# A change to a kernel

A Trainium2 kernel in raw Bass. Each change is traced through the code before it is run; then its result is given, and at the end why.

## The inputs

The reference program's inputs, by name, type and shape:

~~~text
L0_attn_x: float32 [8, 512, 256]
L0_attn_Wq: float32 [256, 1024]
L0_attn_Wk: float32 [256, 1024]
L0_attn_Wv: float32 [256, 1024]
L0_attn_Wb: float32 [256, 8]
L0_attn_Wa: float32 [256, 8]
L0_attn_A_log: float32 [8]
L0_attn_dt_bias: float32 [8]
L0_attn_Wg: float32 [256, 1024]
L0_attn_o_norm_w: float32 [128]
L0_attn_Wo: float32 [1024, 256]
L0_attn_W_fc: float32 [256, 1024]
L0_attn_W_proj: float32 [1024, 256]
L0_ffn_gate_W: float32 [8, 256]
L0_ffn_W_gate: float32 [8, 1024, 256]
L0_ffn_W_up: float32 [8, 1024, 256]
L0_ffn_W_down: float32 [8, 256, 1024]
~~~

## The kernel

This version passes the check below. Parts that the changes do not touch are left out, as marked.

~~~python
from contextlib import ExitStack
import numpy as np
import concourse.bass as bass
from concourse import mybir
F32 = mybir.dt.float32
F32R = mybir.dt.float32r
I32 = mybir.dt.int32
ALU = mybir.AluOpType
ACT = mybir.ActivationFunctionType
X = mybir.AxisListType.X
P = 128
BATCH, SEQ, D = 8, 512, 256
# ... lines 13 to 18 stand in the diff
TOKENS = BATCH * SEQ
HD = H * DK
G = 2
HG = H // G
GW = HG * DK
L0, LEVELS = 4, 7
FB = F // P
WCOLS = 3 * KD * F
ROWS = 256
RB = ROWS // P
ETILES = (TOKENS * TOPK + E * (ROWS - 1)) // ROWS
MAXT = TOKENS // ROWS
BIG, SMALL = 15, 9
BROWS = 2 * ROWS
SLOTS = BIG + SMALL
BB = BROWS // P
XPARTS = 4
LN_EPS, RMS_EPS = 1e-5, 1e-6
DEAD = 110.0
ROUND = 1.5 * 2 ** 23
EXP_ZERO = -87.33654
ROOT_MAGIC = 1597463007.0
NBETA, GAM, GTOT, MEAN = (8 * n for n in range(4))
RINV = MEAN + 1
NSC = MEAN + 2
# ... lines 44 to 50 left out
class Chain:
    def __init__(self, eng, sem, base=0):
        self.eng, self.sem, self.base, self.n = eng, sem, base, 0
    def link(self, ins):
        self.n += 1
        ins.then_inc(self.sem, 1)
        self.eng.wait_ge(self.sem, self.base + self.n)
# ... lines 58 to 64 left out
def program(nc, x, Wq, Wk, Wv, Wb, Wa, A_log, dt_bias, Wg, o_norm_w, Wo, W_fc, W_proj,
            gate_W, W_gate, W_up, W_down, out):
    x_tiles = x.rearrange("b (c p) d -> (b c) p d", p=P)
    out_tiles = out.rearrange("b (c p) d -> (b c) p d", p=P)
    hT_d = nc.dram_tensor("hT_d", [TILES, P, D], F32)
# ... lines 70 to 79 stand in the diff
        def sem(name):
            return ctx.enter_context(nc.semaphore(name))
# ... lines 82 to 86 left out
        tile_iota = sb("tile_iota", [1, ETILES])
# ... lines 88 to 94 left out
        dec = sb("dec", [P, TILES, NSC])
# ... lines 96 to 106 left out
        mrow_v = sb("mrow_v", [P, 2])
        mrow_r = sb("mrow_r", [P, 2])
# ... lines 109 to 120 stand in the diff
        def at(name, shape):
            return attention.enter_context(nc.sbuf_tensor(name, shape, F32))
        lead = at("lead", [P, 4 * HD])
        aP = at("aP", [P, 2, H, 2, P])
        weights = at("weights", [P, 5 * KD * HD])
        wvg_hi, wvg_lo = (at(n, [P, 2, KD, HD]) for n in ("wvg_hi", "wvg_lo"))
        hT_hi, hT_lo = (at(n, [P, KD, P]) for n in ("hT_hi", "hT_lo"))
        x4 = at("x4", [P, HD])
# ... lines 129 to 132 left out
        x2, m_s, mT, x1, xf, xfT = (at(n, [P, D]) for n in ("x2", "m_s", "mT", "x1", "xf", "xfT"))
        q_s, k_s = (at(n, [P, HD]) for n in ("q_s", "k_s"))
# ... lines 135 to 155 left out
        psF = [ctx.enter_context(nc.psum_tensor(f"ps_front{n}", [P, GW], F32)) for n in range(2)]
        psB = [ctx.enter_context(nc.psum_tensor(f"ps_back{n}", [P, GW], F32)) for n in range(2)]
# ... lines 158 to 188 left out
        x1_stored, xf_stored = sem("x1_stored"), sem("xf_stored")
# ... lines 190 to 219 left out
        TE = TILES * E
        z_b, az_b, tt_b, s_b, s2_b, p_b, den_b = (V3(a[:, 0:TE]) for a in (xi, yi, ti, r_s, u_s, qsg, o_s))
        al1, al2, e1, e2 = (oT[:, n * H:(n + 1) * H] for n in range(4))
        sd, se, pi = V3(xi[:, 0:TE]), V3(yi[:, 0:TE]), V3(pi_t[:, :])
# ... lines 224 to 228 left out
        need3 = hid[:, 3 * TE:3 * TE + E * MAXT].rearrange("p (e n) -> p e n", e=E)
        need = [r_s[:, 136 + 8 * n:144 + 8 * n] for n in range(4)]
        posk = r_s[:, 256:256 + TILES * TOPK].rearrange("p (t k) -> p t k", k=TOPK)
        tef, tef2, tef3 = (r_s[0:1, 640 + 40 * n:640 + 40 * n + ETILES] for n in range(3))
        pairs_odd, cums = r_s[:, 768:784].rearrange("p (a e) -> p a e", a=2), [r_s[:, 784 + 16 * n:800 + 16 * n].rearrange("p (a e) -> p a e", a=2) for n in range(2)]
        odd_base = r_s[:, 816:817]
        PAIRS_B = CHUNKS * TOPK
        pos_col, pos_lane = (r_s[:, n:n + TILES * TOPK] for n in (448, 512))
        lane_hot = [a[:, :].rearrange("p (n l) -> p n l", n=PAIRS_B) for a in (kd0, vb)]
# ... lines 238 to 251 stand in the diff
        wt_banks = (psI[0][0], psI[0][1], psI[1][0])
        wnat_loaded = [sem("wnat_loaded0"), sem("wnat_loaded1")]
# ... lines 254 to 256 left out
        w_hi, w_lo = ([sb(f"w_{n}{p}", [P, 3, KD * F]) for p in range(2)] for n in ("hi", "lo"))
        eh_hi, eh_lo = (sb(f"eh_{n}", [P, FB, BROWS]) for n in ("hi", "lo"))
# ... lines 259 to 266 stand in the diff
        PIECES = 3 * QUARTERS
        PIECES_AT = {BROWS: [[m] for m in range(FB)], ROWS: [[0], [1], [2], [], [3], [4], [5], []]}
# ... lines 269 to 273 left out
        xT_filled, xT_hi_ready, xT_ready = sem("xT_filled"), sem("xT_hi_ready"), sem("xT_ready")
        gu_filled = [sem(f"gu_filled{n}") for n in range(NSLOT)]
        sact_ready = [sem(f"sact_ready{n}") for n in range(NSLOT)]
        eh_ready = [sem(f"eh_ready{n}") for n in range(NSLOT)]
# ... lines 278 to 290 stand in the diff
        ND_GLOG, ND_DEC = 23, 38
        alphaT = o_s[:, 0:2 * P].rearrange("p (n t) -> p n t", n=2)
        SK_D, SK_A, SK_P = 10, 4, 3
        def dve_decays(dve):
            V = nc.vector
            ch = Chain(dve, dec_dve)
            dve.wait_ge(ba_ready, BATCH + 2)
# ... lines 298 to 335 left out
            V.memset(dec[:, 0:TILES:CHUNKS, GAM:GTOT + H], 0.0).then_inc(dec_dve, 1)
        def act_decays_in(act):
            A = nc.scalar.activation
# ... lines 339 to 343 left out
        def act_decays_out(act):
            A = nc.scalar.activation
# ... lines 346 to 359 left out
        def dve_late(dve):
# ... lines 361 to 415 left out
            ch.link(V.tensor_scalar(need[1], pairs_odd[:, 0, :], float(BROWS), None, ALU.mult))
            ch.link(V.tensor_scalar(need[2], b[:, 0, :], float(BROWS), None, ALU.mult))
            ch.link(V.tensor_scalar(need[3], b[:, 1, :], odd_base, float(ROWS), ALU.add, ALU.mult))
# ... lines 419 to 422 left out
            ch.link(V.tensor_tensor(posf, posf, over_tiles(need[2]), ALU.add))
            ch.link(V.tensor_tensor(posf, posf, sd, ALU.add))
# ... lines 425 to 431 stand in the diff
            for n, t in ((0, tef), (1, tef2)):
                ch.link(V.tensor_tensor(te3, tile_iota[:, :].unsqueeze(2).to_broadcast([1, ETILES, E]), ends[0:1, n, :].unsqueeze(1).to_broadcast([1, ETILES, E]), ALU.is_ge))
                ch.link(V.tensor_reduce(t, te3, X, ALU.add))
            ch.link(V.tensor_scalar(tef3, tile_iota[:, :], ends[0:1, 0, E - 1:E], None, ALU.is_lt))
# ... lines 436 to 438 left out
            ch.link(V.tensor_scalar(tef, tef, float(E - 1), None, ALU.min))
# ... lines 440 to 445 left out
            dve.wait_ge(tables_made, 2)
            def hots(b, p, first):
                if not first:
                    dve.wait_ge(pairs_used, b - 1)
                pairs = bass.ds(b * PAIRS_B, PAIRS_B)
                repeated = lambda a: a.unsqueeze(1).to_broadcast([P, PAIRS_B, a.shape[1]])
                ch = Chain(dve, pairs_dve, b)
                V.tensor_tensor(lane_hot[p], repeated(numbers), per_head(pos_lane[:, pairs], P), ALU.is_equal)
                ch.link(V.tensor_tensor(col_hot[p], repeated(numbers[:, 0:ETILES * RB]), per_head(pos_col[:, pairs], ETILES * RB), ALU.is_equal))
                V.tensor_tensor(col_hot[p], col_hot[p], per_head(tokens[:, pairs], ETILES * RB), ALU.mult).then_inc(pairs_ready, 1)
            for p in range(2):
                hots(p, p, True)
            with dve.Fori(1, BATCH // 2) as i:
# ... lines 459 to 465 stand in the diff
                V.tensor_tensor(piece(w_lo[p], m).bitcast(F32R), piece(w_raw, m), piece(w_hi[p], m), ALU.subtract).then_inc(split[n], 1)
            def rows_T(j, p, rows):
                for k in range(KD):
                    dve.wait_ge(xT_hi_ready, KD * j + k + 1)
                    V.tensor_tensor(xT_lo[p][:, k, 0:rows].bitcast(F32R), psF[k][:, 0:rows], xT_hi[p][:, k, 0:rows], ALU.subtract).then_inc(xT_ready, 1)
            def low_h(j, rows, fb):
# ... lines 472 to 478 stand in the diff
                    dve.wait_ge(eh_split[s], n + 1)
                    V.tensor_tensor(eh[:, s, 0:rows], sact[:, s, 0:rows], psG[2 * s + 1][:, 0:rows], ALU.mult).then_inc(eh_ready[s], 1)
                    if fb > 0:
                        low_h(j, rows, fb - 1)
                    if after:
                        for m in PIECES_AT[rows][fb]:
                            low(m, j + 1, 1 - p)
                low_h(j, rows, FB - 1)
                if after:
# ... lines 488 to 526 stand in the diff
            def quarter(n, p, i):
                act.wait_ge(wst_stored[p], 48 * i + 48)
                for w in range(3):
                    act.wait_ge(wt_filled, 3 * n + w + 1)
                    A(wst[:, p, w], wt_banks[w][:, :], ACT.Copy).then_inc(wst_ready, 1)
            def sinkhorn(r, prepare):
                act.wait_ge(sk_dve, SK_D * r + 2)
                A(se, sd, ACT.Exp).then_inc(sk_act, 1)
                act.wait_ge(sk_dve, SK_D * r + 3)
                A(rowl, rows_, ACT.Ln).then_inc(sk_act, 1)
# ... lines 537 to 539 left out
                A(se, sd, ACT.Exp).then_inc(sk_act, 1)
                act.wait_ge(sk_pe, SK_P * r + 3)
                A(coll, psB[0][:, 0:E], ACT.Ln).then_inc(sk_act, 1)
                if prepare:
                    quarter(2 * r + 1, 1, r)
            with act.Fori(0, QN // 2) as r:
                sinkhorn(r, True)
            with act.Fori(QN // 2, ROUNDS) as r:
# ... lines 548 to 553 stand in the diff
                    A(xT_hi[p][:, k, 0:rows].bitcast(F32R), psF[k][:, 0:rows], ACT.Copy).then_inc(xT_hi_ready, 1)
            def high(m, j, p):
                n = m // QUARTERS
                act.wait_ge(expert_loaded[n], 16 * j + 16)
                A(piece(w_hi[p], m).bitcast(F32R), piece(w_raw, m), ACT.Copy).then_inc(hi_ready[n], 1)
            def high_h(j, rows, fb):
# ... lines 560 to 566 stand in the diff
                    act.wait_ge(gu_filled[s], n + 1)
                    A(sact[:, s, 0:rows], psG[2 * s][:, 0:rows], ACT.Silu).then_inc(sact_ready[s], 1)
                    if fb > 0:
                        high_h(j, rows, fb - 1)
                    if after:
                        for m in PIECES_AT[rows][fb]:
                            high(m, j + 1, 1 - p)
                high_h(j, rows, FB - 1)
                if after:
# ... lines 576 to 601 stand in the diff
            return ins
        def pe_late(pe):
            MM = nc.tensor.matmul
# ... lines 605 to 613 left out
            def sinkhorn(r, prepare):
# ... lines 615 to 617 left out
                nc.tensor.transpose(psF[0][0:E, 0:P], colm, ident[:, :]).then_inc(sk_pe, 1)
                pe.wait_ge(sk_dve, SK_D * r + 7)
                MM(psF[1][:, 0:E], ones[0:E, :], cdiag, start=True, stop=True).then_inc(sk_pe, 1)
                pe.wait_ge(sk_dve, SK_D * r + 9)
                MM(psB[0][:, 0:E], ones[:, :], cols_, start=True, stop=True).then_inc(sk_pe, 1)
# ... lines 623 to 631 left out
            def pairs(b, p, first=False, last=False):
                pe.wait_ge(pairs_ready, b + 1)
                for n in range(PAIRS_B):
                    ins = MM(psB[1][:, 0:ETILES * RB], lane_hot[p][:, n, :], col_hot[p][:, n, :], start=first and n == 0, stop=last and n == PAIRS_B - 1)
                ins.then_inc(pairs_used, 1)
# ... lines 637 to 641 left out
            def rows_T(j, p, rows, gathers):
                pe.wait_ge(xrow_loaded[p], 16 * gathers)
                pe.wait_ge(xT_ready, KD * j + 1)
                for k in range(KD):
                    for r in range(rows // P):
                        last = nc.tensor.transpose(psF[k][:, r * P:(r + 1) * P], xrow[p][:, r, k * P:(k + 1) * P], ident[:, :])
                    last.then_inc(xT_filled, 1)
            def slot(j, p, rows, big, after, gathers=None):
                pe.wait_ge(xT_ready, KD * j + KD + 1)
                for w in range(2):
                    pe.wait_ge(split[w], QUARTERS * (j + 1))
                for fb in range(FB):
                    s, n = fb % NSLOT, FB // NSLOT * j + fb // NSLOT
                    pe.wait_ge(eh_ready[s], n + 1)
                    for w in range(2):
                        for k in range(KD):
                            c = k * F + fb * P
                            last = exact(MM, psG[2 * s + w][:, 0:rows], [a[p][:, w, c:c + P] for a in (w_hi, w_lo)],
                                         [a[p][:, k, 0:rows] for a in (xT_hi, xT_lo)], k == 0, k == KD - 1)
                    last.then_inc(gu_filled[s], 1)
                if after:
                    rows_T(j + 1, 1 - p, after, gathers)
                pe.wait_ge(split[2], QUARTERS * (j + 1))
                for r in range(rows // P):
                    if r % RB == 0:
                        pe.wait_ge(y_evac[r // RB], (big if r else j) + 1)
                    for fb in range(FB):
                        if r == 0:
                            s, n = fb % NSLOT, FB // NSLOT * j + fb // NSLOT
                            pe.wait_ge(eh_split[s], n + 2)
                        last = exact(MM, psB[r // RB][:, r % RB * D:(r % RB + 1) * D], [a[:, fb, r * P:(r + 1) * P] for a in (eh_hi, eh_lo)],
                                     [a[p][:, 2, fb * D:(fb + 1) * D] for a in (w_hi, w_lo)], fb == 0, fb == FB - 1)
                    if r % RB == RB - 1:
                        last.then_inc(y_filled[r // RB], 1)
            pe.wait_ge(te_ready, 1)
            rows_T(0, 0, BROWS, BB)
            with pe.Fori(0, SMALL) as i:
                slot(2 * i, 0, BROWS, i, ROWS, RB * i + RB)
                slot(2 * i + 1, 1, ROWS, None, BROWS, BB * i + 2 * BB)
            with pe.Fori(SMALL, SLOTS // 2 - 1) as i:
                slot(2 * i, 0, BROWS, 2 * i - SMALL, BROWS, BB * i + BB + SMALL * (RB - BB))
                slot(2 * i + 1, 1, BROWS, 2 * i + 1 - SMALL, BROWS, BB * i + 2 * BB)
            slot(SLOTS - 2, 0, BROWS, BIG - 2, BROWS, BB * (SLOTS // 2) + SMALL * (RB - BB))
            slot(SLOTS - 1, 1, BROWS, BIG - 1, None)
        def pool_late(pool):
            for s in eh_ready:
                pool.sem_inc(s, 1)
# ... lines 689 to 731 stand in the diff
                    sp.wait_ge(wt_filled, 3 * n - 3)
                    sp.sem_inc(sp_turn, 1)
                e, r0 = n // CHUNKS, n % CHUNKS * (F // CHUNKS)
                for w, W in enumerate((W_gate, W_up)):
                    sp.dma_start(wnat[:, p, w].rearrange("p (f d) -> p f d", f=2), W[e][bass.ds(r0, 2 * P)].rearrange("(f p) d -> p f d", p=P)).then_inc(wnat_loaded[p], 16)
                sp.dma_start(wnat[:, p, 2].rearrange("p (k f) -> p k f", k=KD), W_down[e][:, bass.ds(r0, 2 * P)].rearrange("(k p) f -> p k f", p=P)).then_inc(wnat_loaded[p], 16)
            def store_quarter(n, p):
                sp.wait_ge(wst_ready, 3 * n + 6)
                sp.sem_inc(sp_turn, 1)
# ... lines 741 to 744 left out
                sp.dma_start(wts_d[e][:, bass.ds(2 * KD * F + c * 2 * D, 2 * D)], wst[:, p, 2]).then_inc(wst_stored[p], 16)
# ... lines 746 to 754 left out
            def load_weights(j, unit, first=False):
                e = sp.value_load(te_i[0:1, bass.ds(unit, 1)] if not isinstance(unit, int) else te_i[0:1, unit:unit + 1], min_val=0, max_val=E - 1)
                for n in range(3):
                    if not first:
                        sp.wait_ge(split[n], QUARTERS * j)
                        sp.sem_inc(sp_turn, 1)
                    sp.dma_start(w_raw[:, n], wts_d[bass.ds(e, 1), :, n * KD * F:(n + 1) * KD * F].rearrange("a p n -> p (a n)")).then_inc(expert_loaded[n], 16)
            sp.wait_ge(te_ready, 1)
            load_weights(0, 0, True)
            load_weights(1, 2 * BIG)
            with sp.Fori(1, SMALL) as i:
                load_weights(2 * i, 2 * i)
                load_weights(2 * i + 1, i + 2 * BIG)
# ... lines 768 to 788 stand in the diff
            sp.dma_start(wba[:, :, 0:H], Wb.rearrange("(k p) n -> p k n", p=P)).then_inc(wba_loaded, 16)
            sp.dma_start(wba[:, :, H:2 * H], Wa.rearrange("(k p) n -> p k n", p=P)).then_inc(wba_loaded, 16)
# ... lines 791 to 800 left out
            with sp.Fori(0, BATCH // NB) as i:
                for p in range(NB):
                    b = NB * i + p
                    sp.wait_ge(pre_hT, 2 * b + 2)
                    sp.sem_inc(sp_turn, 1)
                    sp.dma_start(hT_d[bass.ds(CHUNKS * b, CHUNKS)].rearrange("c p (k n) -> p c k n", k=KD), hTb[p]).then_inc(hT_stored[p], 16)
            for p in range(NB):
                sp.wait_ge(hT_stored[p], 16 * (BATCH // NB) + 16)
# ... lines 809 to 814 left out
            def blocks_to_lanes(f, q):
                for n in (2, 3):
                    sp.wait_ge(front_evac[n % 2], f_evac(f, FU_KKQ + n))
                    sp.sem_inc(sp_turn, 1)
# ... lines 819 to 822 left out
                sp.sem_inc(sp_turn, 1)
                sp.dma_start(lane_l[:, 0:W16 * W16], lt_d[:, :]).then_inc(lt_loaded, 16)
            def lanes_to_blocks(f):
                sp.wait_ge(xy_ready, f + 1)
                sp.sem_inc(sp_turn, 1)
                sp.dma_start(xy_d[:, :, :], lane_x[:, :, 0:W16 * W16]).then_inc(xy_stored, 16)
                sp.wait_ge(xy_stored, 16 * f + 16)
                sp.sem_inc(sp_turn, 1)
                if not (isinstance(f, int) and f == 0):
                    for g in range(G):
                        sp.wait_ge(x_ready[g], 2 * f - 1)
                        sp.sem_inc(sp_turn, 1)
                    sp.wait_ge(xcopied, f)
                    sp.sem_inc(sp_turn, 1)
                for b in range(NB16):
                    c = slice(W16 * b, W16 * (b + 1))
                    sp.dma_start(x4[c, :].rearrange("p (h n) -> p h n", h=H)[:, :, c],
                                 xy_d[H * b:H * (b + 1), 0, :].rearrange("h (i n) -> i h n", i=W16)).then_inc(x4_loaded, 16)
# ... lines 841 to 850 stand in the diff
                    sp.wait_ge(front_filled[1], f_filled(t, FU_G + 1))
                    sp.sem_inc(sp_turn, 1)
                    load_hT(t + 2, p)
                    sp.wait_ge(d_ready, f + 1)
                    sp.sem_inc(sp_turn, 1)
# ... lines 856 to 871 left out
            sp.sem_inc(sp_turn, 1)
# ... lines 873 to 888 left out
            sp.wait_ge(x1_stored, 16 * TILES + 16)
            sp.wait_ge(xf_stored, 16 * TILES + 16)
            sp_late(sp)
        @block.gpsimd
        def _(pool):
            pool.memset(ones[:, :], 1.0).then_inc(consts, 1)
            pool.memset(state[:, :], 0.0).then_inc(consts, 1)
            pool.iota(iota_i[:, 0, :], pattern=[[0, P]], base=0, channel_multiplier=1).then_inc(consts, 1)
            pool.iota(iota_i[:, 1, :], pattern=[[1, P]], base=0, channel_multiplier=0).then_inc(consts, 1)
            pool.iota(tile_iota[:, :], pattern=[[1, ETILES]], base=0, channel_multiplier=0, allow_small_or_imprecise_dtypes=True).then_inc(consts, 1)
            pool.iota(thresholds[:, :], pattern=[[ROWS, MAXT]], base=0, channel_multiplier=0, allow_small_or_imprecise_dtypes=True).then_inc(consts, 1)
            pool.iota(rank_w[:, :], pattern=[[-1, E]], base=E, channel_multiplier=0, allow_small_or_imprecise_dtypes=True).then_inc(consts, 1)
            pool.wait_ge(consts, 7)
            pool.affine_select(out=incl[:, :], in_=ones[:, :], compare_op=ALU.is_ge, fill=0.0, base=0,
                               pattern=[[1, P]], channel_multiplier=-1).then_inc(consts, 1)
            pool.affine_select(out=upper[:, :], in_=ones[:, :], compare_op=ALU.is_gt, fill=0.0, base=0,
                               pattern=[[1, P]], channel_multiplier=-1).then_inc(consts, 1)
            pool.affine_select(out=lower, in_=ones[:, :], compare_op=ALU.is_gt, fill=0.0, base=0,
                               pattern=[[-1, P]], channel_multiplier=1).then_inc(consts, 1)
            pool.affine_select(out=ident[:, :], in_=ones[:, :], compare_op=ALU.is_equal, fill=0.0, base=0,
                               pattern=[[1, P]], channel_multiplier=-1).then_inc(consts, 1)
# ... lines 910 to 934 left out
            def link(ins, chain, n):
                ins.then_inc(chain, 1)
                pool.wait_ge(chain, n)
                pool.sem_inc(pool_turn, 1)
            def first_root(v, r, chain, n):
                link(pool.tensor_scalar(r.bitcast(I32), v.bitcast(I32), -0.5, ROOT_MAGIC, ALU.mult, ALU.add), chain, n)
            def roots(v, r, a, chain, n, ready):
                first_root(v, r, chain, n + 1)
                for k in range(3):
# ... lines 944 to 947 left out
                    last = pool.tensor_tensor(r, a, r, ALU.mult)
# ... lines 949 to 1040 left out
        def _(act):
            A = nc.scalar.activation
# ... lines 1043 to 1209 left out
        def _(dve):
# ... lines 1211 to 1216 left out
            for l in range(3):
                ins = V.scalar_tensor_tensor(wide[:, l, :], xor, float(1 << L0 + l), lower, ALU.is_ge, ALU.mult)
            ch.link(ins)
            for l in range(2):
                ins = V.tensor_tensor(left(level_mask[:, l, :], L0 + l, 1), left(wide[:, l, :], L0 + l), left(wide[:, l + 1, :], L0 + l), ALU.subtract)
# ... lines 1222 to 1228 left out
            for n in range(XPARTS):
                dve.wait_ge(x_loaded[n], 16)
                with dve.Fori(n * BATCH // XPARTS, (n + 1) * BATCH // XPARTS) as b:
                    ch = Chain(dve, pre_dve, 3 * b)
                    for c in range(CHUNKS):
                        ins = V.bn_stats(pbst4[:, c, :], x_all[:, bass.ds(CHUNKS * b + c, 1), :].rearrange("p t d -> p (t d)"))
                    ch.link(ins)
                    dve.sem_inc(dve_turn, 1)
                    for c in range(CHUNKS):
                        ins = V.bn_aggr(pmv4[:, c, :], pbst4[:, c, :])
# ... lines 1239 to 1251 left out
            with dve.Fori(0, BATCH // 2) as i:
                for p in range(2):
# ... lines 1254 to 1257 left out
                    for c in range(CHUNKS):
                        ins = V.tensor_scalar(hb[p][:, c, :], x_all[:, bass.ds(CHUNKS * b + c, 1), :].rearrange("p t d -> p (t d)"), pmean4[:, c:c + 1], phs4[:, c:c + 1], ALU.subtract, ALU.mult)
# ... lines 1260 to 1270 left out
            def decay_products(f):
                dve.wait_ge(alpha_loaded, 16 * f + 16)
                for g in range(G):
                    s = slice(g * GW, (g + 1) * GW)
                    ins = V.tensor_tensor_scan(dT_flat[:, s], alpha_b[:, s], eye4[:, :], 0.0, ALU.mult, ALU.add)
# ... lines 1276 to 1282 left out
            def delta_products(f, q, n):
                u = FU_KKQ + n
                dve.wait_ge(front_filled[u % 2], f_filled(f, u))
                for h in range(2):
                    c = 2 * n + h
                    d = dT[:, c, :].unsqueeze(1).to_broadcast([P, 2, P])
                    ins = V.scalar_tensor_tensor(aP[:, q, c], psF[u % 2][:, h * 2 * P:(h + 1) * 2 * P].rearrange("p (a n) -> p a n", a=2), nbh[:, q, c:c + 1], d, ALU.mult, ALU.mult)
                ins.then_inc(front_evac[u % 2], 1)
            def lanes(f):
# ... lines 1292 to 1297 left out
                rows = lambda a, w, h: at_m(a, w)[:, :, h * W16 * w:(h + 1) * W16 * w].rearrange("p m (a c) -> p m a c", c=W16)
                ch.link(V.tensor_copy(at_m(xl, 1)[:, :, W16:W16 + 1], at_m(lane_l[:, :], 1)[:, :, 1:2]))
                for w in (2, 4, 8):
# ... lines 1301 to 1308 left out
                    for m, a in parts:
                        ins = V.tensor_tensor(prod[:, m, a], cube(l21, 3)[:, m, a], cube(x11, 2)[:, m, a], ALU.mult)
                    ch.link(ins)
                    ch.link(V.tensor_reduce(t21.rearrange("p m n a -> p m a n"), prod, X, ALU.add))
                    for m, a in parts:
                        ins = V.tensor_tensor(prod[:, m, a], cube(x22, 3)[:, m, a], cube(t21, 2)[:, m, a], ALU.mult)
# ... lines 1315 to 1332 left out
            def state_in(t, p):
# ... lines 1334 to 1337 left out
                for g in range(G):
                    u = BU_KS + g
                    dve.wait_ge(back_filled[u % 2], b_filled(t, u))
                    for h in range(HG):
                        c = g * HG + h
                        s = slice(c * DK, (c + 1) * DK)
                        ins = V.scalar_tensor_tensor(r_s[:, s], psB[u % 2][:, h * DK:(h + 1) * DK], sc[:, p, GAM + c:GAM + c + 1], vb[:, s], ALU.mult, ALU.subtract)
# ... lines 1345 to 1352 left out
            def state_out(t, p):
                for g in range(G):
                    u = BU_KDU + g
                    dve.wait_ge(back_filled[u % 2], b_filled(t, u))
                    for h in range(HG):
                        c = g * HG + h
                        s = slice(c * DK, (c + 1) * DK)
                        ins = V.scalar_tensor_tensor(state[:, s], state[:, s], sc[:, p, GTOT + c:GTOT + c + 1], psB[u % 2][:, h * DK:(h + 1) * DK], ALU.mult, ALU.add)
# ... lines 1361 to 1369 left out
            def tail_o(t):
                dve.wait_ge(or_ready, t + 1)
                dve.wait_ge(gw_ready, t + 1)
                for h in range(H):
                    s = slice(h * DK, (h + 1) * DK)
                    ins = V.scalar_tensor_tensor(o_s[:, s], o_s[:, s], or_[:, 0, h:h + 1], gw[:, s], ALU.mult, ALU.mult)
# ... lines 1376 to 1469 left out
        def _(pe):
            MM = nc.tensor.matmul
# ... lines 1472 to 1733 left out
~~~

## The check

Each version is built for the chip and then run in the instruction-level simulator with its race detector on. The run must end, and the outputs must be finite and agree with the reference within bounds. A version can fail by a data race, a semaphore race, a deadlock, NaN or inf, wrong values, a read of memory that it has not written, or a refusal by the build. The simulator fills memory that was never written with NaN and refuses most reads of bytes that still belong to an earlier tile.

## Change 1, to the kernel above

~~~diff
--- before.py
+++ after.py
@@ -13,6 +13,7 @@
 H, DK, F = 8, 128, 1024
 E, TOPK, ROUNDS, EPSILON = 8, 2, 20, 0.05
 KD = D // P
+DW = D + 16
 CHUNKS = SEQ // P
 TILES = BATCH * CHUNKS
 PAIRS = TILES // 2 - 1
@@ -70,10 +71,8 @@
     alphaT_d = nc.dram_tensor("alphaT_d", [TILES * H, P], F32)
     lt_d = nc.dram_tensor("lt_d", [LANES, W16 * W16], F32)
     xy_d = nc.dram_tensor("xy_d", [LANES, 2, W16 * W16], F32)
-    x1_d = nc.dram_tensor("x1_d", [TILES, P, D], F32)
-    xf_d = nc.dram_tensor("xf_d", [TILES, P, D], F32)
+    xf_d = nc.dram_tensor("xf_d", [TILES, P, DW], F32)
     wts_d = nc.dram_tensor("wts_d", [E, P, WCOLS], F32)
-    ys_d = nc.dram_tensor("ys_d", [ETILES * ROWS, D], F32)
     with ExitStack() as ctx:
         def sb(name, shape, dt=F32):
             return ctx.enter_context(nc.sbuf_tensor(name, shape, dt))
@@ -109,12 +108,13 @@
         os_ = sb("os", [P, 2, H])
         or_ = sb("or", [P, 2, H])
         pi_t = sb("pi_t", [P, TILES * E])
-        posi = sb("posi", [P, TILES, TOPK], I32)
         te_i = sb("te_i", [1, ETILES], I32)
-        pidx = sb("pidx", [P, 2, CHUNKS, TOPK], I32)
         list_i = sb("list_i", [P, ETILES * RB], I32)
         ridx = sb("ridx", [P, 2, BB], I32)
-        pw = sb("pw", [P, 2, CHUNKS, TOPK])
+        sidx = sb("sidx", [P, 2, BB], I32)
+        aidx = sb("aidx", [P, 2, BB], I32)
+        wsel = sb("wsel", [P, 2, BB])
+        wboth = sb("wboth", [P, 2, BB, TOPK])
         with nc.sbuf_tensor("x_all", [P, TILES, D], F32) as x_all:
             pass
         attention = ExitStack()
@@ -238,14 +238,17 @@
         col_hot = [a[:, 0:PAIRS_B * ETILES * RB].rearrange("p (n l) -> p n l", n=PAIRS_B) for a in (y4, v_s)]
         numbers = g_s[:, 0:P]
         tokens = g_s[:, P:P + TILES * TOPK]
-        xf_rows = xf_d.rearrange("t p d -> (t p) d")
+        xf_rows, out_rows = xf_d.rearrange("t p d -> (t p) d"), out.rearrange("b s d -> (b s) d")
+        dec_flat, COLS = dec[:, :, :].rearrange("p t n -> p (t n)"), ETILES * RB
+        token_f, pad_f = dec_flat[:, 0:COLS], dec_flat[:, COLS:2 * COLS]
+        which = dec_flat[:, 2 * COLS:4 * COLS].rearrange("p (c k) -> p c k", k=TOPK)
+        dest_i = dec_flat[:, 4 * COLS:5 * COLS].bitcast(I32)
         te3 = u_s[0:1, 512:512 + ETILES * E].rearrange("p (j e) -> p j e", e=E)
         sk_dve, sk_act, sk_pe = sem("sinkhorn_dve"), sem("sinkhorn_act"), sem("sinkhorn_pe")
         rt_dve, rt_pe, pi_ready = sem("routing_dve"), sem("routing_pe"), sem("pi_ready")
         te_ready = sem("te_ready")
-        pidx_ready = sem("pidx_ready")
         tables_made, pairs_dve, pairs_ready, pairs_used = (sem(n) for n in ("tables_made", "pairs_dve", "pairs_ready", "pairs_used"))
-        list_ready, ridx_ready = sem("list_ready"), sem("ridx_ready")
+        list_ready, ridx_ready, list_dve = sem("list_ready"), sem("ridx_ready"), sem("list_dve")
         pool_turn, sp_turn, dve_turn, pe_turn = sem("pool_turn"), sem("sp_turn"), sem("dve_turn"), sem("pe_turn")
         QN = E * CHUNKS
         wnat, wst = (weights[:, n * 6 * 2 * D:(n + 1) * 6 * 2 * D].rearrange("p (q w n) -> p q w n", q=2, w=3) for n in range(2))
@@ -259,8 +262,8 @@
         eh = sb("eh", [P, 2, BROWS])
         sact = sb("sact", [P, 2, BROWS])
         xT_hi, xT_lo = ([sb(f"xT_{n}{p}", [P, KD, BROWS]) for p in range(2)] for n in ("hi", "lo"))
-        xrow = [sb(f"xrow{p}", [P, BB, D]) for p in range(2)]
-        ybuf = [sb(f"ybuf{p}", [P, BB * D]) for p in range(2)]
+        xrow = [sb(f"xrow{p}", [P, BB, DW]) for p in range(2)]
+        acc = [sb(f"acc{p}", [P, BB * D]) for p in range(2)]
         psG = [psI[0][0], psI[0][1], psI[1][0], psI[1][1]]
         NSLOT = 2
         QUARTERS = 4
@@ -278,13 +281,10 @@
         eh_hi_ready = [sem(f"eh_hi_ready{n}") for n in range(NSLOT)]
         eh_split = [sem(f"eh_split{n}") for n in range(NSLOT)]
         y_filled, y_evac = [sem("y_filled0"), sem("y_filled1")], [sem("y_evac0"), sem("y_evac1")]
-        y_stored = [sem("y_stored0"), sem("y_stored1")]
-        x14_loaded = [sem("x14_loaded0"), sem("x14_loaded1")]
-        gathered = [sem("gathered0"), sem("gathered1")]
-        mix_dve, mixed = sem("mix_dve"), sem("mixed")
-        out_stored = [sem("out_stored0"), sem("out_stored1")]
-        xb2 = [a[:, :].rearrange("p (c d) -> p c d", c=CHUNKS) for a in (q_s, k_s)]
-        yg = [lead[:, n * 2 * HD:(n + 1) * 2 * HD].rearrange("p (c k d) -> p c k d", c=CHUNKS, k=TOPK) for n in range(2)]
+        pi_stored, dest_ready, sidx_ready = sem("pi_stored"), sem("dest_ready"), sem("sidx_ready")
+        wboth_ready, wsel_ready = sem("wboth_ready"), sem("wsel_ready")
+        acc_loaded = [sem("acc_loaded0"), sem("acc_loaded1")]
+        rows_added = sem("rows_added")
         SOFTPLUS_TERMS = [1 / 13, 1 / 11, 1 / 9, 1 / 7, 1 / 5, 1 / 3]
         EXP_TERMS = [1 / 720, 1 / 120, 1 / 24, 1 / 6, 1 / 2, 1.0]
         LOG2E, LN2_HI, LN2_LO = 1.4426950408889634, 0.693359375, -2.1219444005469057e-4
@@ -425,7 +425,6 @@
             for k, h in enumerate((hot, hot2)):
                 ch.link(V.tensor_tensor(cand, h, posf, ALU.mult))
                 ch.link(V.tensor_reduce(posk[:, :, k], cand, X, ALU.add))
-            ch.link(V.tensor_copy(posi[:, :, :], posk))
             ch.link(V.tensor_scalar(cums[1][0:1, 0, :] if cum is cums[0] else cums[0][0:1, 0, :], cum[0:1, 0, :], 2.0, None, ALU.mult))
             ends = cums[1] if cum is cums[0] else cums[0]
             ch.link(V.tensor_scalar(ends[0:1, 1, :], cum[0:1, 1, :], odd_base[0:1], None, ALU.add))
@@ -459,7 +458,18 @@
                 for p in range(2):
                     hots(2 * i + p, p, False)
             dve.wait_ge(pairs_used, BATCH)
-            V.tensor_copy(list_i[:, :], psB[1][:, 0:ETILES * RB]).then_inc(list_ready, 1)
+            entry = psB[1][:, 0:COLS]
+            ch = Chain(dve, list_dve)
+            ch.link(V.tensor_scalar(token_f, entry, -1.5, 0.5, ALU.add, ALU.mult))
+            ch.link(V.tensor_scalar(token_f, token_f, ROUND, None, ALU.add))
+            ch.link(V.tensor_scalar(token_f, token_f, -ROUND, 0.0, ALU.add, ALU.max))
+            V.tensor_copy(list_i[:, :], token_f).then_inc(list_ready, 1)
+            ch.link(V.scalar_tensor_tensor(which[:, :, 0], token_f, -2.0, entry, ALU.mult, ALU.add))
+            V.tensor_scalar(pad_f, entry, 0.0, float(1 << 16), ALU.is_equal, ALU.mult)
+            ch.link(V.tensor_scalar(which[:, :, 1], which[:, :, 0], -1.0, None, ALU.add))
+            ch.link(V.tensor_tensor(pad_f, pad_f, token_f, ALU.add))
+            V.tensor_scalar(which[:, :, 0], which[:, :, 1], -1.0, 1.0, ALU.mult, ALU.add).then_inc(dest_ready, 1)
+            V.tensor_copy(dest_i, pad_f).then_inc(dest_ready, 1)
             def low(m, j, p):
                 n = m // QUARTERS
                 dve.wait_ge(hi_ready[n], QUARTERS * j + m % QUARTERS + 1)
@@ -472,7 +482,17 @@
                 s, n = fb % NSLOT, FB // NSLOT * j + fb // NSLOT
                 dve.wait_ge(eh_hi_ready[s], n + 1)
                 V.tensor_tensor(eh_lo[:, fb, 0:rows].bitcast(F32R), eh[:, s, 0:rows], eh_hi[:, fb, 0:rows], ALU.subtract).then_inc(eh_split[s], 1)
-            def slot(j, p, rows, after):
+            def add_rows(j, p, rows, big, gathers):
+                dve.wait_ge(wsel_ready, j + 1)
+                dve.wait_ge(acc_loaded[p], 16 * gathers)
+                for n in range(rows // ROWS):
+                    dve.wait_ge(y_filled[n], (big if n else j) + 1)
+                    for r in range(RB):
+                        c = n * RB + r
+                        y = acc[p][:, c * D:(c + 1) * D]
+                        ins = V.scalar_tensor_tensor(y, psB[n][:, r * D:(r + 1) * D], wsel[:, p, c:c + 1], y, ALU.mult, ALU.add)
+                    ins.then_inc(y_evac[n], 1)
+            def slot(j, p, rows, after, big, gathers):
                 for fb in range(FB):
                     s, n = fb % NSLOT, FB // NSLOT * j + fb // NSLOT
                     dve.wait_ge(sact_ready[s], n + 1)
@@ -488,39 +508,18 @@
                     rows_T(j + 1, 1 - p, after)
                     for m in range(sum(map(len, PIECES_AT[rows])), PIECES):
                         low(m, j + 1, 1 - p)
+                add_rows(j, p, rows, big, gathers)
             for m in range(PIECES):
                 low(m, 0, 0)
             rows_T(0, 0, BROWS)
             with dve.Fori(0, SMALL) as i:
-                slot(2 * i, 0, BROWS, ROWS)
-                slot(2 * i + 1, 1, ROWS, BROWS)
+                slot(2 * i, 0, BROWS, ROWS, i, BB * i + BB)
+                slot(2 * i + 1, 1, ROWS, BROWS, None, RB * i + RB)
             with dve.Fori(SMALL, SLOTS // 2 - 1) as i:
-                for p in range(2):
-                    slot(2 * i + p, p, BROWS, BROWS)
-            slot(SLOTS - 2, 0, BROWS, BROWS)
-            slot(SLOTS - 1, 1, BROWS, None)
-            def places(b, p):
-                V.tensor_copy(pidx[:, p], posi[:, bass.ds(b * CHUNKS, CHUNKS), :]).then_inc(pidx_ready, 1)
-            dve.wait_ge(pi_ready, 1)
-            for p in range(2):
-                places(p, p)
-            def mix(b, p, i):
-                ch = Chain(dve, mix_dve, 2 * b)
-                ch.link(V.tensor_copy(pw[:, p], pi[:, bass.ds(b * CHUNKS, CHUNKS), 0:TOPK]))
-                dve.wait_ge(x14_loaded[p], 16 * i + 16)
-                dve.wait_ge(gathered[p], 128 * i + 128)
-                for k in range(TOPK):
-                    for c in range(CHUNKS):
-                        ins = V.scalar_tensor_tensor(xb2[p][:, c, :], yg[p][:, c, k, :], pw[:, p, c, k:k + 1], xb2[p][:, c, :], ALU.mult, ALU.add)
-                    if k == 0:
-                        ch.link(ins)
-                ins.then_inc(mixed, 1)
-            with dve.Fori(0, BATCH // 2 - 1) as i:
-                for p in range(2):
-                    mix(2 * i + p, p, i)
-                    places(2 * i + p + 2, p)
-            for p in range(2):
-                mix(BATCH - 2 + p, p, BATCH // 2 - 1)
+                slot(2 * i, 0, BROWS, BROWS, 2 * i - SMALL, BB * i + BB)
+                slot(2 * i + 1, 1, BROWS, BROWS, 2 * i + 1 - SMALL, BB * i + BB + SMALL * (RB - BB))
+            slot(SLOTS - 2, 0, BROWS, BROWS, BIG - 2, BB * (SLOTS // 2))
+            slot(SLOTS - 1, 1, BROWS, None, BIG - 1, BB * (SLOTS // 2) + SMALL * (RB - BB))
         def act_late(act):
             A = nc.scalar.activation
             act.preload_act_table_set("natural_log_exp_and_others")
@@ -548,6 +547,9 @@
                 sinkhorn(r, False)
             act.wait_ge(sk_dve, SK_D * ROUNDS)
             A(pi, la[:, :, :], ACT.Exp).then_inc(pi_ready, 1)
+            act.wait_ge(pi_ready, 1)
+            with nc.allow_non_contiguous_dma(reason="two weights to each row"):
+                act.dma_start(xf_d[:, :, D:D + TOPK].rearrange("t p k -> p t k"), pi[:, :, 0:TOPK]).then_inc(pi_stored, 16)
             def rows_T(j, p, rows):
                 for k in range(KD):
                     act.wait_ge(xT_filled, KD * j + k + 1)
@@ -560,7 +562,7 @@
                 s, n = fb % NSLOT, FB // NSLOT * j + fb // NSLOT
                 act.wait_ge(eh_ready[s], n + 2)
                 A(eh_hi[:, fb, 0:rows].bitcast(F32R), eh[:, s, 0:rows], ACT.Copy).then_inc(eh_hi_ready[s], 1)
-            def slot(j, p, rows, after, use, big, row):
+            def slot(j, p, rows, after):
                 for fb in range(FB):
                     s, n = fb % NSLOT, FB // NSLOT * j + fb // NSLOT
                     act.wait_ge(eh_ready[s], n + 1)
@@ -576,26 +578,18 @@
                     rows_T(j + 1, 1 - p, after)
                     for m in range(sum(map(len, PIECES_AT[rows])), PIECES):
                         high(m, j + 1, 1 - p)
-                act.wait_ge(y_stored[p], 16 * use + 16)
-                for n in range(rows // ROWS):
-                    act.wait_ge(y_filled[n], (big if n else j) + 1)
-                    A(ybuf[p][:, n * RB * D:(n + 1) * RB * D], psB[n][:, :], ACT.Copy).then_inc(y_evac[n], 1)
-                for n in range(rows // ROWS):
-                    act.wait_ge(y_evac[n], (big if n else j) + 2)
-                act.dma_start(ys_d[bass.ds(row, rows), :].rearrange("(r p) d -> p r d", p=P), ybuf[p][:, 0:rows // P * D].rearrange("p (r d) -> p r d", d=D)).then_inc(y_stored[p], 16)
             act.preload_act_table_set("silu_and_others")
             for m in range(PIECES):
                 high(m, 0, 0)
             rows_T(0, 0, BROWS)
             with act.Fori(0, SMALL) as i:
-                slot(2 * i, 0, BROWS, ROWS, i, i, i * BROWS)
-                slot(2 * i + 1, 1, ROWS, BROWS, i, None, i * ROWS + BIG * BROWS)
+                slot(2 * i, 0, BROWS, ROWS)
+                slot(2 * i + 1, 1, ROWS, BROWS)
             with act.Fori(SMALL, SLOTS // 2 - 1) as i:
                 for p in range(2):
-                    big = 2 * i + p - SMALL
-                    slot(2 * i + p, p, BROWS, BROWS, i, big, big * BROWS)
+                    slot(2 * i + p, p, BROWS, BROWS)
             for p in range(2):
-                slot(SLOTS - 2 + p, p, BROWS, None if p else BROWS, SLOTS // 2 - 1, BIG - 2 + p, (BIG - 2 + p) * BROWS)
+                slot(SLOTS - 2 + p, p, BROWS, None if p else BROWS)
         def exact(MM, out_, w, x, start, stop):
             for n, (a, b) in enumerate(((0, 0), (0, 1), (1, 0))):
                 ins = MM(out_, w[a].bitcast(F32R), x[b].bitcast(F32R), start=start and n == 0, stop=stop and n == 2)
@@ -689,43 +683,82 @@
             pool.sem_inc(xT_ready, 1)
             for s in y_evac + eh_split:
                 pool.sem_inc(s, 1)
-            for s in y_stored + out_stored:
-                pool.sem_inc(s, 16)
             pool.wait_ge(back_evac[BU_LG % 2], b_evac(TILES, BU_LG))
             pool.sem_inc(pool_turn, 1)
             pool.iota(numbers, pattern=[[1, P]], base=0, channel_multiplier=0, allow_small_or_imprecise_dtypes=True).then_inc(tables_made, 1)
-            pool.iota(tokens.rearrange("p (t k) -> p t k", k=TOPK), pattern=[[P, TILES], [0, TOPK]], base=0, channel_multiplier=1, allow_small_or_imprecise_dtypes=True).then_inc(tables_made, 1)
-            def gather_rows(j, p, rows, column, first=False):
-                if not first:
-                    pool.wait_ge(xT_filled, KD * (j - 1))
-                    pool.sem_inc(pool_turn, 1)
+            pool.iota(tokens.rearrange("p (t k) -> p t k", k=TOPK), pattern=[[TOPK * P, TILES], [1, TOPK]], base=1, channel_multiplier=TOPK, allow_small_or_imprecise_dtypes=True).then_inc(tables_made, 1)
+            def gather_rows(j, p, rows, column):
                 n = rows // P
                 pool.tensor_copy(ridx[:, p, 0:n], list_i[:, bass.ds(column, n)]).then_inc(ridx_ready, 1)
                 pool.wait_ge(ridx_ready, j + 1)
                 pool.sem_inc(pool_turn, 1)
                 for r in range(n):
                     pool.indirect_dma_start(xrow[p][:, r, :], None, xf_rows, bass.IndirectOffsetOnAxis(ap=ridx[:, p, r:r + 1], axis=0)).then_inc(xrow_loaded[p], 16)
+            def row_weights(j, p, rows, column):
+                n = rows // P
+                pool.wait_ge(xT_filled, KD * j + KD)
+                pool.sem_inc(pool_turn, 1)
+                pool.tensor_copy(aidx[:, p, 0:n], list_i[:, bass.ds(column, n)]).then_inc(sidx_ready, 1)
+                pool.tensor_copy(sidx[:, p, 0:n], dest_i[:, bass.ds(column, n)]).then_inc(sidx_ready, 1)
+                pool.tensor_tensor(wboth[:, p, 0:n, :], xrow[p][:, 0:n, D:D + TOPK], which[:, bass.ds(column, n), :], ALU.mult).then_inc(wboth_ready, 1)
+                pool.wait_ge(wboth_ready, j + 1)
+                pool.sem_inc(pool_turn, 1)
+                pool.wait_ge(sidx_ready, 2 * j + 2)
+                pool.sem_inc(pool_turn, 1)
+                pool.tensor_tensor(wsel[:, p, 0:n], wboth[:, p, 0:n, 0], wboth[:, p, 0:n, 1], ALU.add).then_inc(wsel_ready, 1)
+            def load_rows(p, rows, added):
+                if not (isinstance(added, int) and added == 0):
+                    pool.wait_ge(rows_added, 16 * added)
+                    pool.sem_inc(pool_turn, 1)
+                for r in range(rows // P):
+                    pool.indirect_dma_start(acc[p][:, r * D:(r + 1) * D], None, out_rows, bass.IndirectOffsetOnAxis(ap=aidx[:, p, r:r + 1], axis=0)).then_inc(acc_loaded[p], 16)
+            def store_rows(j, p, rows, big):
+                for n in range(rows // ROWS):
+                    pool.wait_ge(y_evac[n], (big if n else j) + 2)
+                    pool.sem_inc(pool_turn, 1)
+                    for r in range(n * RB, n * RB + RB):
+                        pool.indirect_dma_start(out_rows, bass.IndirectOffsetOnAxis(ap=sidx[:, p, r:r + 1], axis=0), acc[p][:, r * D:(r + 1) * D], None,
+                                                bounds_check=TOKENS - 1, oob_is_err=False).then_inc(rows_added, 16)
+            def rows_of(j):
+                return ROWS if j % 2 and j < 2 * SMALL else BROWS
+            def column_of(j):
+                if j >= 2 * SMALL:
+                    return (j - SMALL) * BB
+                return BIG * BB + j // 2 * RB if j % 2 else j // 2 * BB
+            def rows_before(j):
+                return sum(rows_of(n) for n in range(j)) // P
+            def big_of(j):
+                return j - SMALL if j >= 2 * SMALL else j // 2
             pool.wait_ge(xf_stored, 16 * TILES + 16)
             pool.sem_inc(pool_turn, 1)
+            pool.wait_ge(pi_stored, 16)
             pool.wait_ge(list_ready, 1)
             pool.sem_inc(pool_turn, 1)
-            gather_rows(0, 0, BROWS, 0, True)
-            gather_rows(1, 1, ROWS, BIG * BB, True)
-            with pool.Fori(1, SMALL) as i:
-                gather_rows(2 * i, 0, BROWS, i * BB)
-                gather_rows(2 * i + 1, 1, ROWS, i * RB + BIG * BB)
-            with pool.Fori(SMALL, SLOTS // 2) as i:
-                for p in range(2):
-                    gather_rows(2 * i + p, p, BROWS, (2 * i + p - SMALL) * BB)
-            for p in range(2):
-                pool.wait_ge(y_stored[p], 16 * (SLOTS // 2) + 16)
-            with pool.Fori(0, BATCH // 2) as i:
-                for p in range(2):
-                    pool.wait_ge(pidx_ready, 2 * i + p + 1)
-                    pool.sem_inc(pool_turn, 1)
-                    for c in range(CHUNKS):
-                        for k in range(TOPK):
-                            pool.indirect_dma_start(yg[p][:, c, k, :], None, ys_d[:, :], bass.IndirectOffsetOnAxis(ap=pidx[:, p, c, k:k + 1], axis=0)).then_inc(gathered[p], 16)
+            gather_rows(0, 0, BROWS, 0)
+            gather_rows(1, 1, ROWS, BIG * BB)
+            pool.wait_ge(x1_stored, 16 * TILES + 16)
+            pool.wait_ge(dest_ready, 2)
+            row_weights(0, 0, BROWS, 0)
+            load_rows(0, BROWS, 0)
+            gather_rows(2, 0, BROWS, BB)
+            with pool.Fori(0, SMALL - 1) as i:
+                row_weights(2 * i + 1, 1, ROWS, i * RB + BIG * BB)
+                gather_rows(2 * i + 3, 1, ROWS, i * RB + RB + BIG * BB)
+                store_rows(2 * i, 0, BROWS, i)
+                load_rows(1, ROWS, (BB + RB) * i + BB)
+                row_weights(2 * i + 2, 0, BROWS, i * BB + BB)
+                gather_rows(2 * i + 4, 0, BROWS, i * BB + 2 * BB)
+                store_rows(2 * i + 1, 1, ROWS, None)
+                load_rows(0, BROWS, (BB + RB) * i + BB + RB)
+            for j in range(2 * SMALL - 2, SLOTS):
+                if j + 1 < SLOTS:
+                    row_weights(j + 1, (j + 1) % 2, rows_of(j + 1), column_of(j + 1))
+                if j + 3 < SLOTS:
+                    gather_rows(j + 3, (j + 1) % 2, rows_of(j + 3), column_of(j + 3))
+                store_rows(j, j % 2, rows_of(j), big_of(j))
+                if j + 1 < SLOTS:
+                    load_rows((j + 1) % 2, rows_of(j + 1), rows_before(j + 1))
+            pool.wait_ge(rows_added, 16 * rows_before(SLOTS))
         def sp_late(sp):
             def load_quarter(n, p, first):
                 if not first:
@@ -768,21 +801,6 @@
             with sp.Fori(SMALL, SLOTS // 2) as i:
                 for p in range(2):
                     load_weights(2 * i + p, 4 * i + 2 * p - 2 * SMALL)
-            for p in range(2):
-                sp.wait_ge(y_stored[p], 16 * (SLOTS // 2) + 16)
-            def load_x1(b, p, i):
-                sp.wait_ge(out_stored[p], 16 * i + 16)
-                sp.sem_inc(sp_turn, 1)
-                sp.dma_start(xb2[p], x1_d[bass.ds(b * CHUNKS, CHUNKS)].rearrange("c p d -> p c d")).then_inc(x14_loaded[p], 16)
-            with sp.Fori(0, BATCH // 2) as i:
-                for p in range(2):
-                    load_x1(2 * i + p, p, i)
-                for p in range(2):
-                    sp.wait_ge(mixed, 2 * i + p + 1)
-                    sp.sem_inc(sp_turn, 1)
-                    sp.dma_start(out_tiles[bass.ds((2 * i + p) * CHUNKS, CHUNKS)].rearrange("c p d -> p c d"), xb2[p]).then_inc(out_stored[p], 16)
-            for p in range(2):
-                sp.wait_ge(out_stored[p], 16 * (BATCH // 2) + 16)
         block = ctx.enter_context(nc.Block())
         @block.sync
         def _(sp):
@@ -841,10 +859,10 @@
             def tail(t):
                 sp.wait_ge(x1_ready, t + 1)
                 sp.sem_inc(sp_turn, 1)
-                sp.dma_start(x1_d[t], x1[:, :]).then_inc(x1_stored, 16)
+                sp.dma_start(out_tiles[t], x1[:, :]).then_inc(x1_stored, 16)
                 sp.wait_ge(xf_ready, t + 1)
                 sp.sem_inc(sp_turn, 1)
-                sp.dma_start(xf_d[t], xf[:, :]).then_inc(xf_stored, 16)
+                sp.dma_start(xf_d[t, :, 0:D], xf[:, :]).then_inc(xf_stored, 16)
             def step(t, p, more, ahead, before):
                 f, q = t + 1, 1 - p
                 if ahead:
~~~

### Trace

1. The hunks, in order.
- `DW = D + 16` = 272.
- `xf_d` becomes [32, 128, 272]; `x1_d` and `ys_d` are dropped.
- `posi`, `pidx`, `pw` are replaced by `sidx`, `aidx`, `wsel`, `wboth`.
- `dec_flat` lays tables over `dec`.
- Semaphores for storing and mixing are swapped for adding ones.
- `xrow` widens to DW; `ybuf` becomes `acc`.
- DVE decodes list entries into `list_i`, `which`, `dest_i`, and `add_rows` takes over the psB evacuation; the mix is gone.
- ACT stores two weights per row into `xf_d` and no longer evacuates.
- Pool encodes `tokens` as 2·token+k+1, gathers rows of `out`, and scatters them back.
- SP drops its output tail; `tail` stores x1 into `out_tiles`.

2. Constants: ETILES = (8192 + 2040)//256 = 39, RB = 2, BB = 4, COLS = 78. `dec` has 32·26 = 832 floats a partition, and the tables use 5·78 = 390, so they fit. `dec` is an `sb` tensor, so it outlives the attention stack. The list decode follows the routing of all tiles; the readers of `dec` are in lines left out.

3. Is the decode right? The iota gives 256t + 2p + k + 1, that is 2·token + k + 1, at most 8192 and exact in fp32. `tensor_scalar(token_f, entry, -1.5, 0.5, ...)` gives token − 0.25 or token + 0.25; adding and subtracting ROUND = 1.5·2^23 yields the token. `which1` = entry − 2·token − 1 = k, and `which0` = 1 − k. A pad entry 0 gives −0.75, then −1, then max 0 gives token 0. Its `pad_f` is 65536 and its weights are 2 and −1, finite. Values hold.

4. DVE hazards in the decode: each read after write sits behind `ch.link`. The unlinked `pad_f` write precedes the linked `which1` op, whose completion is waited on before `pad_f + token_f`; strict FIFO on the engine covers it. `scalar_tensor_tensor(..., token_f, -2.0, entry, ...)` has one PSUM tensor, which the Trainium skill's PSUM page allows. `dest_ready` reaches 2 from the last two ops, and Pool waits for 2.

5. Does PE overwrite psB[1] while `entry` is read? PE's slot 0 waits `split[...]`, which DVE increments in `low(m, 0, 0)` after the decode. Ordered.

6. Weights: ACT waits `pi_ready` 1, then moves `pi[:, :, 0:TOPK]` to `xf_d[:, :, D:D + TOPK]`, both [128, 32, 2]. Is column 0:TOPK final at that point? The old mix read the same columns after `pi_ready`; whether DVE writes `pi` later is in lines 361–415, left out. The printed lines show only ACT writing it. Pool waits `pi_stored` 16 before the first gather.

7. Who writes every byte that `gather_rows` reads? `tail` writes columns 0:256 and ACT writes 256:258. Columns 258:272 of `xf_d` have no writer, yet `xrow[p][:, r, :]` takes all 272. So 14 columns of NaN fill are copied into `xrow`. Consumers: PE transposes take columns below 256, and `wboth` takes `D:D + TOPK`. No arithmetic touches the NaN. Only a check on the DMA copy itself could object; this stays open as a risk.

8. Pool trips. Prologue: gathers 0, 1, 2; `row_weights(0)` waits xT_filled 2; `load_rows(0)`. Trip i=0: weights 1, gather 3, store 0, load 1 with added = 4 = rows_before(1), weights 2, gather 4, store 1, load 2 with added = 6. Trip i=3: stores 6 and 7; load 7 with added 22 = 3·6+4. Trip i=7: gather 17 at column 14+2+60 = 76, weights 16 at 32, gather 18 at 36 = column_of(18), load 16 with added 48 = 8·6. The static part runs j=16..23: gather 19 at (19−9)·4 = 40, and the final wait is 16·78 = 1248, since 15·4 + 9·2 = 78. Counts agree.

9. Could Pool, PE and DVE block each other? At step j Pool waits xT_filled 2(j+1)+2, raised by PE's rows_T(j+1) within slot j before the y matmuls. That needs xrow j+1, gathered already, and DVE/ACT work preceding `add_rows(j)`. Store j waits y_evac j+2, raised by `add_rows(j)`, which needs wsel j and acc j, both issued earlier. PE's next y needs y_evac j+1+1 from that same `add_rows`. No cycle.

10. Are `acc_loaded` and `y` counts right in DVE? Even slot i: 4i+4. Odd slot under 18: 2i+2. Slot 19 (i=9): 40 − 18 = 22 = 9·2 + 4. Slot 23: 48 − 18 = 30 = 18 + 12. `y_filled[1]` uses big = i, then 2i−9, then 13 and 14, as in PE. Pool's `+ 2` matches its own initial increment of y_evac.

11. Buffer reuse. `xrow[p]` is regathered after `wboth_ready` and after xT_filled, so both readers have finished. `ridx[p]` was read by gathers that PE awaited through `xrow_loaded`. `aidx[p]` and `wsel[p]` are rewritten after store j−1 waited y_evac, which follows DVE's `acc_loaded` wait and its read of wsel. `sidx[p]` and `acc[p]` are rewritten after `rows_added` covered store j−1.

12. Is read-modify-write of `out` ordered between slots? The DMA page states that the same queue orders nothing and that the completion semaphore must be awaited. `load_rows` for slot j+1 waits 16·rows_before(j+1), the sum of every store issued so far, so no partial count can satisfy it. x1 is covered by `x1_stored` 16·TILES+16 before the first load.

13. Do the four scatters in one slot conflict? They are unordered with each other. A slot serves one expert, and a token picks an expert at most once, so destinations differ. Pads carry 65536 against `bounds_check=TOKENS - 1` and are dropped, so row 0 is not written falsely. A pad's read of row 0 happens after earlier stores landed. A detector that used the whole of `out` per scatter would complain; actual rows are disjoint.

14. Operands: Pool ops touch SBUF only; `add_rows` has one PSUM tensor, one SBUF tensor and a [P,1] fp32 scalar. Space grows by 512 bytes for `xrow` and about 160 for small tiles, less 384 removed. The total cannot be formed.

15. Weighing: the counts, reuse and decode close. The riskiest new access is the gather of unwritten columns 258:272; the slices `k * P:(k + 1) * P` and `D:D + TOPK` keep that fill out of all arithmetic. Next come the hidden writers of `pi` and the scatters' detector treatment. The forecast is that the version passes, with the unwritten columns as the leading way to be wrong.

Verdict before the run: it passes the check (chance of passing: 62 in 100).

### Result

The version produced NaN or inf.

~~~text
NonfiniteError: xf_d has 1792 nan elements, 5.147058823529411% of the runs that the gather moves
~~~

## Trying a fix

Step 7 found it: columns 258:272 of `xf_d` have no writer. A gather of 128 rows carries 128 × 14 = 1792 NaN elements, and 14/272 is the reported 5.147 percent. Ending each row at the last weight, `D + TOPK`, leaves no unwritten column to move.

~~~diff
--- before.py
+++ after.py
@@ -14,5 +14,5 @@
 E, TOPK, ROUNDS, EPSILON = 8, 2, 20, 0.05
 KD = D // P
-DW = D + 16
+DW = D + TOPK
 CHUNKS = SEQ // P
 TILES = BATCH * CHUNKS
~~~

With DW = 258, `tail` writes columns 0:256 and the ACT store writes 256:258, so the gather moves only written data. All slices stay inside the row, fp32 alignment holds, each `xrow` shrinks by 224 bytes a partition, and no count changes. Later risks are untouched: the four unordered scatters into `out` and the dropped pad indices, neither of which the failed run necessarily reached. Chance of passing: 77 in 100.

The patched version passed the check.

The pass confirms that rows ending at `D + TOPK` leave the gathers nothing unwritten to read; the patched version was not run on a chip. The patch cures the fault in one line. It gives up only the padding, and with it a row pitch of 1088 bytes, a multiple of 64, for one of 1032. The pass also covers the scatters and the reuse of `dec` that the forecast held open.

## Why change 1 failed

The deciding rule is the check's: memory never written holds NaN, and most reads of it fail. The simulator applies it to the source of the gather itself, not only to what arithmetic consumes. Before the change the gathers moved rows of `D` floats, and `tail` wrote all of each row.

A chip would not be harmed by this fault: the transposes take `k * P:(k + 1) * P`, below column 256, and `wboth` takes `D:D + TOPK`, so the padding reaches no result. That follows from the code; it was not run on a chip.

The trace in hindsight. Step 7 found the bytes, then reasoned "No arithmetic touches the NaN" and left "a check on the DMA copy itself" open. The unproved assumption was that only arithmetic counts as a read. The check lists "a read of memory that it has not written" and NaN as failures, and a DMA reads its source. Four printed lines settle it on every schedule: `DW = D + 16`, the two stores into `xf_d`, and the whole-row gather. Step 15 ranked this risk first and still forecast a pass; it should have decided the verdict.

The counts of steps 8, 10 and 14 hold on a recount, apart from a small gap in step 10, whose list of `big` omits `2 * i + 1 - SMALL` for odd slots. Step 12 overstates the DMA page when it says that "the same queue orders nothing": within one ring a later packet's write comes after an earlier packet's read. A read or a write after an earlier write is not ordered there, and nothing is ordered across engines, so the wait on `rows_added` that it checks is still needed.

To carry over. When a change pads the rows of a DRAM tensor and later moves whole rows, add up the columns its writers cover and compare with the width the DMA reads. Unused padding is still read by the copy.
